# A change to a kernel

A Trainium2 kernel in raw Bass. Each change is traced through the code before it is run; then its result is given, and at the end why.

## The inputs

From the reference program:

~~~python
kernel_name = 'mk_seq_postln_d1_jaxref_r8_bc5ac0'
_drawn_inputs = setup_inputs
def setup_inputs(seed: int=0):
    np.random.seed(seed)
    _w = jnp.asarray
    def _L0_attn_setup():
        import jax, jax.numpy as jnp
        import numpy as np
        B, S, E, H = (2, 256, 512, 32)
        D = E // H
        ROPE_BASE = 10000.0
        MASK_VAL = -66504.0
        def _rope(x, cos, sin):
            x1, x2 = jnp.split(x, 2, axis=-1)
            return jnp.concatenate([x1 * cos - x2 * sin, x2 * cos + x1 * sin], axis=-1)
        key = jax.random.key(seed)
        k1, k2, k3, k4, k5 = jax.random.split(key, 5)
        return {'hidden_states': jax.random.normal(k1, (B, S, E), dtype=jnp.float32), 'qkv_w': jax.random.normal(k2, (E, 3 * E), dtype=jnp.float32) * 0.02, 'qkv_b': jax.random.normal(k3, (3 * E,), dtype=jnp.float32) * 0.02, 'out_w': jax.random.normal(k4, (E, E), dtype=jnp.float32) * 0.02, 'out_b': jax.random.normal(k5, (E,), dtype=jnp.float32) * 0.02}
    _L0_attn_in = _L0_attn_setup()
    def _L0_ffn_setup():
        import jax, jax.numpy as jnp
        import numpy as np
        NUM_EXPERTS = 8
        RANK = 32
        ALPHA = 16.0
        TOP_K = 2
        TEMPERATURE = 1.0
        GAMMA = 0.5
        SOFT_TOPK_TEMP = 0.5
        N_GRAM = 2
        EPS = 1e-06
        key = jax.random.key(seed)
        ks = jax.random.split(key, 6)
        d_in, d_out = (512, 512)
        Bsz, T = (4, 256)
        x = jax.random.normal(ks[0], (Bsz, T, d_in), dtype=jnp.float32)
        W = jax.random.normal(ks[1], (d_out, d_in), dtype=jnp.float32) / np.sqrt(d_in)
        b = jax.random.normal(ks[2], (d_out,), dtype=jnp.float32) * 0.01
        A = jax.random.normal(ks[3], (d_in, RANK), dtype=jnp.float32) / np.sqrt(d_in)
        Bmat = jax.random.normal(ks[4], (RANK, d_out), dtype=jnp.float32) * 0.01
        LiMEs = jax.random.normal(ks[5], (NUM_EXPERTS, RANK), dtype=jnp.float32) * 0.1
        return {'x': x, 'W': W, 'b': b, 'A': A, 'Bmat': Bmat, 'LiMEs': LiMEs}
    _L0_ffn_in = _L0_ffn_setup()
    _d = {'L0_attn_hidden_states': _L0_attn_in['hidden_states'], 'L0_attn_qkv_w': _L0_attn_in['qkv_w'], 'L0_attn_qkv_b': _L0_attn_in['qkv_b'], 'L0_attn_out_w': _L0_attn_in['out_w'], 'L0_attn_out_b': _L0_attn_in['out_b'], 'L0_ffn_W': _L0_ffn_in['W'], 'L0_ffn_b': _L0_ffn_in['b'], 'L0_ffn_A': _L0_ffn_in['A'], 'L0_ffn_Bmat': _L0_ffn_in['Bmat'], 'L0_ffn_LiMEs': _L0_ffn_in['LiMEs']}
    _x0 = _d['L0_attn_hidden_states']
    _d['L0_attn_hidden_states'] = jax.random.normal(jax.random.fold_in(jax.random.key(seed), 1), (2, 1024, 512), dtype=_x0.dtype)
    del _x0
    return _d
def setup_inputs(seed=0):
    import zlib
    import numpy as np
    out = dict(_drawn_inputs(seed))
    spreads = {}
    factors = {'L0_attn_qkv_w': 3.565,
     'L0_attn_qkv_b': 6.16,
     'L0_attn_out_w': 3.141,
     'L0_attn_out_b': 2.971,
     'L0_ffn_b': 8.0,
     'L0_ffn_A': 8.0,
     'L0_ffn_Bmat': 8.0,
     'L0_ffn_LiMEs': 8.0}
    for name, (base, spread) in spreads.items():
        noise = np.random.default_rng([zlib.crc32(name.encode()), seed]).standard_normal(out[name].shape)
        drawn = base * np.exp(spread * noise) if base else spread * noise
        out[name] = jnp.asarray(drawn.astype(out[name].dtype))
    for name, factor in factors.items():
        out[name] = (out[name] * factor).astype(out[name].dtype)
    return out
~~~

## The kernel

This version passes the check below. Parts that the changes do not touch are left out, as marked.

~~~python
import concourse.bass as bass
from concourse import mybir
from contextlib import ExitStack
F32, F32R, BF16 = mybir.dt.float32, mybir.dt.float32r, mybir.dt.bfloat16
ALU, ACT, AX = mybir.AluOpType, mybir.ActivationFunctionType, mybir.AxisListType
RMAX = bass.bass_isa.ReduceOp.max
P = 128
BATCH, SEQ, EMB, HEADS = 2, 1024, 512, 32
TOKENS = BATCH * SEQ
DIM = EMB // HEADS
HALF = DIM // 2
KT = EMB // P
HG = 4
GROUPS = BATCH * HEADS // HG
CHUNK = 512
PARTS = 3
ROWS = 6 * DIM
MASK = -66504.0
SCALE = DIM ** -0.5
LN_EPS = 1e-5
TILES = SEQ // P
# ... lines 22 to 27 stand in the diff
RCHUNKS = TOKENS // RC
STEPS = [(j, h) for j in range(TILES) for h in range(2) if 512 * (h + 1) > P * j]
NS = len(STEPS)
MSTEPS = [(7, 0), (4, 1), (7, 1), (5, 1), (6, 0), (6, 1), (0, 0), (5, 0), (2, 0), (4, 0), (3, 0), (1, 0)]
LEAD = 7
LAG = 2
PRING = 4
# ... lines 35 to 50 left out
def load_chunk(sp, early, ctx_scratch, recip_scratch, b, ts, p):
    for blk in range(KT):
        src = ctx_scratch[bass.ds(b * 8 + 2 * blk, 2), :, :, ts]
        sp.dma_start(early.ctx_raw[p][:, blk, :], src.rearrange("o h d t -> (o h d) t")).then_inc(early.c_loaded[p], 16)
        src = recip_scratch[bass.ds(b * 8 + 2 * blk, 2), :, ts].rearrange("o h t -> (o h) t")
        sp.dma_start(early.recip_b[p][:, blk, :], src.unsqueeze(1).to_broadcast([8, DIM, RC])).then_inc(early.c_loaded[p], 16)
def by_batch(scratch):
    return scratch.rearrange("(b g) h t -> b (g h t)", b=BATCH).rearrange("b (p f) -> p b f", p=P)
class Early:
    def __init__(self, nc, ctx):
        sb = lambda n, s, d=F32: ctx.enter_context(nc.sbuf_tensor(n, s, d))
        sem = lambda n: ctx.enter_context(nc.semaphore(n))
        self.wts = [(sb(f"{n}_hi", [P, KT, w], F32R), sb(f"{n}_lo", [P, KT, w], F32R)) for n, w in (("o", EMB), ("f", FFN))]
        self.w_raw = [sb("o_raw", [P, KT, EMB]), sb("f_raw", [P, KT, FFN])]
# ... lines 65 to 70 left out
def project_block(nc, t, qk_scratch, v_all, first, consts):
    ident, mask = consts
    xT, wqkv, bqk, bv, cos, sin2 = t["xT"], t["wqkv"], t["bqk"], t["bv"], t["cos"], t["sin2"]
    with ExitStack() as ctx:
        sb = lambda n, s, d=F32: ctx.enter_context(nc.sbuf_tensor(n, s, d))
        sem = lambda n: ctx.enter_context(nc.semaphore(n))
# ... lines 77 to 92 left out
        pair_ps = [ctx.enter_context(nc.psum_tensor(f"pair_ps{i}", [P, 2, 512], F32)) for i in range(2)]
        v_ps = [ctx.enter_context(nc.psum_tensor(f"v_ps{i}", [P, 512], F32)) for i in range(2)]
# ... lines 95 to 117 left out
        def _(sp):
# ... lines 119 to 127 left out
            sp.dma_start(v_bias[:, :], bv.partition_broadcast(P)).then_inc(tables_loaded, 16)
# ... lines 129 to 131 left out
            with sp.Fori(0, BATCH) as b:
                for c in range(2):
# ... lines 134 to 136 left out
                    sp.sem_inc(sp_gate, 1)
                    nxt = (2 * b + 1) * CHUNK if c == 0 else (2 - 2 * b) * CHUNK
                    sp.dma_start(x_raw[:, :, :], xT[:, :, bass.ds(nxt, CHUNK)]).then_inc(x_loaded, 16)
# ... lines 140 to 156 left out
        def _(act):
            for i in range(2):
                act.sem_inc(stored[i], 1)
            act.sem_inc(pair_free, 2)
            def split_w(i):
                act.wait_ge(w_loaded[i], 16)
                act.activation(w_hi[:, :, PIECES[i][0]:PIECES[i][1]], raw_piece(i), ACT.Copy).then_inc(w_hi_done, 1)
            split_w(0)
            act.wait_ge(x_head_loaded, 16)
            act.activation(x_hi[0][:, 0:KT // 2, :], x_raw[:, 0:KT // 2, :], ACT.Copy).then_inc(x_head_hi, 1)
            act.wait_ge(x_loaded, 16)
            act.activation(x_hi[0][:, KT // 2:, :], x_raw[:, KT // 2:, :], ACT.Copy).then_inc(x_hi_done, 1)
# ... lines 169 to 171 left out
            with act.Fori(0, BATCH) as b:
                for c in range(2):
                    for p in range(5):
                        m = 8 * b + 4 * c + p
                        if p < 4:
# ... lines 177 to 182 left out
                            act.sem_inc(pair_free, 1)
                        if p > 0:
                            act.wait_ge(rest_done, m)
                            act.activation(parts[(p - 1) % 2][:, 1], rest[:, :, :], ACT.Copy).then_inc(mid_done, 1)
                        if p < 4:
                            act.wait_ge(rot_done, m + 1)
                            act.wait_ge(stored[p % 2], STORES * (4 * b + 2 * c + p // 2) + 1)
                            act.activation(parts[p % 2][:, 0], rotated[p % 2][:, :, :], ACT.Copy).then_inc(hi_done, 1)
                        if p == X_TURN:
                            act.wait_ge(x_loaded, 16 * (2 * b + c) + 32)
                            act.activation(x_hi[1 - c][:, :, :], x_raw[:, :, :], ACT.Copy).then_inc(x_hi_done, 1)
        @block.vector
        def _(dve):
            dve.sem_inc(v_free, 2)
            dve.sem_inc(ab_free, 2)
            def split_w(n):
                lo, hi = PIECES[PIECE_ORDER[n]]
                dve.wait_ge(w_hi_done, n + 1)
                dve.tensor_tensor(w_lo[:, :, lo:hi], raw_piece(PIECE_ORDER[n]), w_hi[:, :, lo:hi].bitcast(F32),
                                  ALU.subtract).then_inc(w_lo_done, 1)
            split_w(0)
            for wait, ks in ((x_head_hi, slice(0, KT // 2)), (x_hi_done, slice(KT // 2, KT))):
                dve.wait_ge(wait, 1)
                last = dve.tensor_tensor(x_lo[0][:, ks, :], x_raw[:, ks, :], x_hi[0][:, ks, :].bitcast(F32), ALU.subtract)
            last.then_inc(x_lo_done, 1)
# ... lines 208 to 210 left out
            with dve.Fori(0, BATCH) as b:
                for c in range(2):
                    for p in range(5):
# ... lines 214 to 216 left out
                        if p < 4:
                            dve.wait_ge(ab_ready, 2 * m + 2)
                            dve.tensor_tensor(with_cos[:, :, :], ab[p % 2][:, :, :],
                                              cs.unsqueeze(1).to_broadcast([P, 2, CHUNK]), ALU.mult).then_inc(cos_done, 1)
                            dve.wait_ge(cos_done, m + 1)
                            dve.sem_inc(ab_free, 1)
                        if p == 4:
                            dve.wait_ge(lo_done, m - 1)
                        if p > 0:
                            dve.wait_ge(hi_done, m)
                            dve.tensor_tensor(rest[:, :, :], rotated[q][:, :, :], parts[q][:, 0], ALU.subtract).then_inc(rest_done, 1)
                        if p < 4:
                            dve.wait_ge(sin_done, 2 * m + 2)
                            dve.tensor_tensor(rotated[p % 2][:, :, :], with_cos[:, :, :], with_sin[p % 2][:, :, :],
                                              ALU.add).then_inc(rot_done, 1)
                        if p > 0:
                            dve.wait_ge(mid_done, m)
                            dve.tensor_tensor(parts[q][:, 2], rest[:, :, :], parts[q][:, 1], ALU.subtract).then_inc(lo_done, 1)
                        if p < 4:
                            dve.wait_ge(v_done, m + 1)
                            dst = v_all[:, bass.ds(8 * b, 8), 4 * c + p, :]
                            dve.tensor_tensor(dst, v_ps[p % 2][:, :].rearrange("p (g f) -> p g f", g=8),
                                              v_bias[:, :].rearrange("p (g f) -> p g f", g=8), ALU.add).then_inc(v_free, 1)
                        if p == X_TURN:
                            dve.wait_ge(x_hi_done, 2 * b + c + 2)
                            dve.tensor_tensor(x_lo[1 - c][:, :, :], x_raw[:, :, :], x_hi[1 - c][:, :, :].bitcast(F32),
                                              ALU.subtract).then_inc(x_lo_done, 1)
        @block.gpsimd
        def _(pool):
            pool.memset(ident[:, :], 0.0).then_inc(const_set, 1)
# ... lines 247 to 254 left out
            with pool.Fori(0, BATCH) as b:
                for c in range(2):
                    for p in range(4):
# ... lines 258 to 260 left out
                        for half in range(2):
                            pool.tensor_tensor(with_sin[p % 2][:, half, :], ab[p % 2][:, 1 - half, :],
                                               sin_t[:, half, c * CHUNK:(c + 1) * CHUNK], ALU.mult).then_inc(sin_done, 1)
# ... lines 264 to 266 left out
        def _(pe):
            with pe.Fori(0, BATCH) as b:
                for c in range(2):
                    pe.wait_ge(x_hi_done, 2 * b + c + 1)
                    terms = ((x_hi[c], w_hi), (x_lo[c], w_hi), (x_hi[c], w_lo))
                    for p in range(4):
# ... lines 273 to 275 left out
                        for half in range(2):
                            w0 = P * (2 * p + half)
                            for i, (xs, ws) in enumerate(terms):
                                if p == 0 and half == 0 and i == 1:
                                    pe.wait_ge(x_lo_done, 2 * b + c + 1)
                                for k in range(KT):
                                    last = pe.matmul(pair_ps[p % 2][:, half, :], ws[:, k, w0:w0 + P], xs[:, k, :],
# ... lines 283 to 286 left out
                        for i, (xs, ws) in enumerate(terms):
                            for k in range(KT):
                                last = pe.matmul(v_ps[p % 2][:, :], xs[:, k, P * p:P * p + P], ws[:, k, 2 * EMB:3 * EMB],
                                                 start=(i + k == 0), stop=(i == 2 and k == KT - 1))
                        last.then_inc(v_done, 1)
def attention_block(nc, t, qk_scratch, v_all, ctx_scratch, sum_scratch, recip_scratch, first, consts, early):
    with ExitStack() as ctx:
        sb = lambda n, s, d=F32: ctx.enter_context(nc.sbuf_tensor(n, s, d))
        sem = lambda n: ctx.enter_context(nc.semaphore(n))
        NR = ROWS + PARTS
        ident, mask = consts
# ... lines 298 to 309 left out
        st_ps = [ctx.enter_context(nc.psum_tensor(f"st_ps{i}", [P, 512], F32)) for i in range(3)]
        mx_ps = [ctx.enter_context(nc.psum_tensor(f"mx_ps{i}", [P, 512], F32)) for i in range(3)]
        o_ps = ctx.enter_context(nc.psum_tensor("o_ps", [P, 2, 512], F32))
        loaded = [first[2]] + [sem(f"loaded{i}") for i in range(1, RING)]
# ... lines 314 to 335 left out
        def mx_unit(g, s, h, extra=0):
            if isinstance(g, int) and g == -2:
                return 4 * (s - (NS - LEAD)) + h
            first = 4 * LEAD
# ... lines 340 to 347 left out
        def span(g, n=1):
            return slice(g, g + n) if isinstance(g, int) else bass.ds(g, n)
        @block.sync
        def _(sp):
            def body(g, r, k, on):
# ... lines 353 to 374 left out
                if isinstance(g, int) and g == GROUPS - 2:
                    for slot in range(RING):
                        sp.wait_ge(ctx_stored[slot], STORES * len(range(slot, GROUPS // BATCH, RING)) + 1)
                    sp.dma_start(early.sums[:, 0, :], by_batch(sum_scratch)[:, 0, :]).then_inc(early.sums_in, 16)
                if isinstance(g, int) and g == GROUPS - 1:
                    sp.wait_ge(early.recip_done, 1)
                    sp.dma_start(by_batch(recip_scratch)[:, 0, :], early.recips[:, 0, :]).then_inc(early.recip_out, 16)
                    sp.wait_ge(early.recip_out, 16)
# ... lines 383 to 389 left out
        def _(pool):
# ... lines 391 to 399 left out
            def body(g, r, k, on):
                for s in range(NS):
                    if s == 0 and on(1):
# ... lines 403 to 405 left out
                        pool.sem_inc(pool_gate, 1)
                        pool.tensor_copy(v_sb[(r + 1) % RING][:, :, :, 0:DIM], src).then_inc(v_staged, 1)
                    if s in DIAG and on(0):
                        for h in range(HG):
                            pool.wait_ge(exp_done, 4 * NS * g + (4 * s + h + 1))
                            pool.sem_inc(pool_gate, 1)
# ... lines 412 to 414 left out
                    if s == M_STEP + 1 and on(1):
# ... lines 416 to 419 left out
                        pool.sem_inc(pool_gate, 1)
                        pool.tensor_copy(m_parts[slot][:, 0, :], neg[:, :]).then_inc(m_rest, 1)
                        pool.wait_ge(m_rest, 3 * g + 4)
                        pool.tensor_tensor(neg_rest[:, :], neg[:, :], m_parts[slot][:, 0, :], ALU.subtract).then_inc(m_rest, 1)
                        pool.wait_ge(m_rest, 3 * g + 5)
                        pool.sem_inc(pool_gate, 1)
                        pool.tensor_copy(m_parts[slot][:, 1, :], neg_rest[:, :]).then_inc(m_rest, 1)
                        pool.wait_ge(m_rest, 3 * g + 6)
                        pool.tensor_tensor(m_parts[slot][:, 2, :], neg_rest[:, :], m_parts[slot][:, 1, :],
                                           ALU.subtract).then_inc(m_split, 1)
            turns(pool, body, -1, GROUPS)
        @block.scalar
        def _(act):
            for i in range(RING):
                act.sem_inc(ctx_stored[i], 1)
            act.wait_ge(fw_loaded, 32)
            for i, (hi, lo) in enumerate(wts):
                act.activation(hi[:, :, :], w_raw[i][:, :, :], ACT.Copy).then_inc(fw_hi, 1)
            def body(g, r, k, on):
                for s in range(NS):
                    if s == LAG and on(-1):
                        act.wait_ge(pv_done, NS * g)
                        act.activation(ctx_sb[(r - 1) % RING][:, 512:], o_ps[:, 1, :], ACT.Copy).then_inc(evac_done, 1)
                    if s == NS - 1 and on(0):
# ... lines 444 to 446 left out
                        act.activation(ctx_sb[r][:, 0:512], o_ps[:, 0, :], ACT.Copy).then_inc(evac_done, 1)
                    if on(0):
                        lo, hi = q_range(s)
                        w = hi - lo
                        for h in range(HG):
# ... lines 452 to 454 left out
                            act.activation(probs[s % PRING][:, h, 0:w], st_ps[(4 * s + h) % 3][:, 0:w], ACT.Exp,
                                           scale=SCALE).then_inc(exp_done, 1)
            turns(act, body, -1, GROUPS + 1)
        @block.vector
        def _(dve):
            def body(g, r, k, on):
                for s in range(NS):
                    if s == M_STEP and on(1):
                        n, bank = m_unit(g, r, on)
# ... lines 464 to 466 left out
                        dve.tensor_scalar(neg[:, :], mx_ps[bank][0:32, 0:P], -1.0, None, ALU.mult).then_inc(max_done, 1)
# ... lines 468 to 477 left out
                    for h in range(HG):
                        dve.wait_ge(mx_done, mx_unit(g, s, h) + 1)
                        bank = mx_bank(g, r, s, h)
                        slot = (r + d) % RING
                        dst = mx_a[slot][:, h, i:i + 1] if half == 0 else mx_b[:, h, i - 4:i - 3]
                        if diag:
                            dve.sem_inc(dve_gate, 1)
                            dve.tensor_tensor_reduce(out=scratch[bank][:, 0:w], in0=mx_ps[bank][:, 0:w], in1=mask[:, 512 - w:512],
                                                     scale=1.0, scalar=-3.0e38, op0=ALU.add, op1=ALU.max,
                                                     accum_out=dst).then_inc(max_done, 1)
                        else:
                            dve.reduce_max(dst, mx_ps[bank][:, 0:w], axis=AX.X).then_inc(max_done, 1)
            turns(dve, body, -2, GROUPS - 1)
            dve.wait_ge(early.sums_in, 16)
            dve.reciprocal(early.recips[:, 0, :], early.sums[:, 0, :]).then_inc(early.recip_done, 1)
        @block.tensor
        def _(pe):
            def score(g, r, s, h):
                j, half = STEPS[s]
                lo, hi = q_range(s)
                bank = st_ps[(4 * s + h) % 3]
# ... lines 499 to 509 left out
            def values(g, r, s):
# ... lines 511 to 514 left out
                if j == 0 and not (isinstance(g, int) and g == 0):
# ... lines 516 to 520 left out
                for h in range(HG):
                    last = pe.matmul(o_ps[32 * h:32 * h + 32, half, lo - 512 * half:hi - 512 * half],
                                     v_sb[r][:, j, h, :], probs[s % PRING][:, h, 0:hi - lo],
                                     start=(j == 0), stop=(j == (3 if half == 0 else 7)))
                last.then_inc(pv_done, 1)
            def body(g, r, k, on):
                for s in range(NS):
                    d, ms = (1, s + LEAD) if s < NS - LEAD else (2, s + LEAD - NS)
                    if s == 0 and isinstance(g, int) and g == 0:
# ... lines 530 to 534 left out
                    if s == M_STEP and on(1):
                        unit, bank = m_unit(g, r, on)
                        pe.wait_ge(comb_done, g + 2)
                        pe.wait_ge(max_done, unit - 2)
                        pe.transpose(mx_ps[bank][0:32, 0:P], mx_a[(r + 1) % RING][:, :, :].rearrange("p h i -> p (h i)"),
                                     ident[:, :]).then_inc(mx_done, 1)
                    for h in range(HG):
                        if on(0):
                            score(g, r, s, h)
                        if on(d):
                            maxima((r + d) % RING, mx_unit(g, s, h), mx_bank(g, r, s, h), ms, h)
                    if s >= LAG and on(0):
                        values(g, r, s - LAG)
# ... lines 548 to 554 stand in the diff
        sb = lambda n, s, d=F32: ctx.enter_context(nc.sbuf_tensor(n, s, d))
        sem = lambda n: ctx.enter_context(nc.semaphore(n))
        two = lambda n, s, d=F32: [sb(f"{n}{i}", s, d) for i in range(2)]
        x_rows, x_bias = two("x_rows", [P, 2, EMB]), two("x_bias", [P, 2, EMB])
        ctx_n = sb("ctx_n", [P, KT, 2, P])
        ctx_hi, ctx_lo = two("ctx_hi", [P, KT, 2, P], F32R), two("ctx_lo", [P, KT, 2, P], F32R)
        y_sb, n1 = two("y_sb", [P, 2, EMB]), two("n1", [P, 2, EMB])
        n1_bias = two("n1_bias", [P, 2, EMB])
        nt_hi, nt_lo = two("nt_hi", [P, KT, P], F32R), two("nt_lo", [P, KT, P], F32R)
        res = v_all[:, :, :, :].rearrange("p g j f -> p (g j f)").rearrange("p (c a e) -> p c a e", c=RCHUNKS, a=2)
        z_sb = sb("z_sb", [P, RCHUNKS, 2, RANK])
        h_sl = sb("h_sl", [P, RCHUNKS, EXPERTS])
        o_bias, f_bias = sb("o_bias", [P, EMB]), sb("f_bias", [P, EMB])
        lm = sb("lm", [P, EXPERTS, RANK])
        b_raw = sb("b_raw", [3 * RANK, EMB])
        b_parts = sb("b_parts", [3 * RANK, EMB], F32R)
# ... lines 571 to 586 stand in the diff
        biases_in, consts_in, eps_set = sem("biases_in"), sem("consts_in"), sem("eps_set")
        cn_done, ch_done, cl_done = sem("cn_done"), sem("ch_done"), sem("cl_done")
        a_done, y_done, bn_done, mv_done = sem("a_done"), sem("y_done"), sem("bn_done"), sem("mv_done")
        std_done, rstd_done, shift_done, n1_done = sem("std_done"), sem("rstd_done"), sem("shift_done"), sem("n1_done")
        xb_done, nb_done = sem("xb_done"), sem("nb_done")
        t_done, nh_done, nl_done = sem("t_done"), sem("nh_done"), sem("nl_done")
# ... lines 593 to 598 stand in the diff
        out_stored = [sem(f"out_stored{i}") for i in range(2)]
        block = ctx.enter_context(nc.Block())
        CL = (2 * KT + 1) * 16
        T0, T1 = 1, RCHUNKS - 1
        def turns(eng, body):
            for c in range(-1, T0):
                body(c, c % 2, c // 2, lambda d, c=c: 0 <= c + d < RCHUNKS)
            with eng.Fori(0, (T1 - T0) // 2) as it:
                for c in (T0, T0 + 1):
                    body(2 * it + c, c % 2, it + c // 2, lambda d: True)
            for c in range(T1, RCHUNKS + 1):
                body(c, c % 2, c // 2, lambda d, c=c: 0 <= c + d < RCHUNKS)
        span = lambda c, n=1: slice(c, c + n) if isinstance(c, int) else bass.ds(c, n)
        def d_bank(i):
            return a_ps[i][:, :] if i < 2 else f_ps[i - 2][:, 0, :]
        @block.sync
        def _(sp):
            def load_x(c, p):
                sp.dma_start(x_rows[p][:, :, :], t["x"][span(c), :, :].rearrange("o p (a e) -> (o p) a e", a=2))\
                    .then_inc(c_loaded[p], 16)
            def load(b, v):
                for p in range(2):
                    c = RCHUNKS // BATCH * b + 2 * v + p
                    sp.wait_ge(cn_done, c + 1)
                    sp.wait_ge(xb_done, c + 1)
                    lo = 2 * RC * v + RC * p
                    ts = slice(lo, lo + RC) if isinstance(v, int) else bass.ds(lo, RC)
                    load_chunk(sp, early, ctx_scratch, recip_scratch, b, ts, p)
                    load_x(c, p)
# ... lines 628 to 645 stand in the diff
                    sp.dma_start(out[bass.ds(2 * it + p, 1), :, :].rearrange("o p (a e) -> (o p) a e", a=2), n1[p][:, :, :])\
                        .then_inc(out_stored[p], 16)
            for p in range(2):
                sp.wait_ge(out_stored[p], 16 * RCHUNKS // 2 + 1)
# ... lines 650 to 656 stand in the diff
                    pool.wait_ge(c_loaded[q], CL * (k + ((p + 1) // 2 + 1)))
                    if on(-1):
                        pool.wait_ge(y_done, 2 * c)
                    for a in range(2):
                        ins = pool.tensor_tensor(x_bias[q][:, a, :], x_rows[q][:, a, :], o_bias[:, :], ALU.add)
# ... lines 662 to 688 stand in the diff
                    for a in range(2):
                        act.wait_ge(t_done, 2 * c + (a - 1))
                        act.activation(nt_hi[a][:, :, :], t_ps[a][:, :].rearrange("p (k q) -> p k q", k=KT), ACT.Copy)\
                            .then_inc(nh_done, 1)
                if on(1):
# ... lines 694 to 709 stand in the diff
                               ACT.Copy).then_inc(zpt_done, 1)
# ... lines 711 to 717 stand in the diff
            def link(ins):
                links[0] += 1
# ... lines 720 to 726 stand in the diff
                    dve.wait_ge(bn_done, 2 * c + (a + 1))
                    dve.sem_inc(dve_gate, 1)
                    dve.bn_aggr(mv[:, a, :], bn[:, a, :]).then_inc(mv_done, 1)
                dve.wait_ge(std_done, c + 1)
                dve.reciprocal(rstd[:, :], std[:, :]).then_inc(rstd_done, 1)
                dve.wait_ge(rstd_done, c + 1)
                dve.scalar_tensor_tensor(out=shift[:, :], in0=mv[:, :, 0], scalar=-1.0, in1=rstd[:, :], op0=ALU.mult,
                                         op1=ALU.mult).then_inc(shift_done, 1)
            def body(c, p, k, on):
                if on(-1):
                    for a in range(2):
                        dve.wait_ge(nh_done, 2 * c + (a - 1))
                        dve.tensor_tensor(nt_lo[a][:, :, :], t_ps[a][:, :].rearrange("p (k q) -> p k q", k=KT),
                                          nt_hi[a][:, :, :].bitcast(F32), ALU.subtract).then_inc(nl_done, 1)
                if on(1):
# ... lines 742 to 745 left out
                    dve.tensor_tensor(ctx_n[:, :, :, :].rearrange("p k a t -> p k t a"),
                                      ctx_raw[q][:, :, :].rearrange("p k (t a) -> p k t a", a=2),
                                      recip_b[q][:, :, :].rearrange("p k (t a) -> p k t a", a=2), ALU.mult)\
                        .then_inc(cn_done, 1)
                    if isinstance(c, int) and c == 0:
                        dve.wait_ge(early.sums_in, 32)
                        dve.reciprocal(early.recips[:, 1, :], early.sums[:, 1, :]).then_inc(early.recip_done, 1)
                    dve.wait_ge(ch_done, c + 2)
                    dve.tensor_tensor(ctx_lo[q][:, :, :, :], ctx_n[:, :, :, :], ctx_hi[q][:, :, :, :].bitcast(F32),
                                      ALU.subtract).then_inc(cl_done, 1)
                if on(0):
                    dve.wait_ge(xb_done, c + 3)
                    for a in range(2):
                        dve.wait_ge(a_done, 2 * c + (a + 1))
                        dve.tensor_tensor(y_sb[p][:, a, :], a_ps[a][:, :], x_bias[p][:, a, :], ALU.add).then_inc(y_done, 1)
# ... lines 761 to 766 stand in the diff
                    for a in range(2):
                        dve.wait_ge(f_done, 2 * c + (a - 1))
                        o = res[:, span(c - 1), a, :].rearrange("p o e -> p (o e)")
                        dve.tensor_tensor(o[:, 0:FH], f_ps[a][:, 0, 0:FH], n1_bias[q][:, a, 0:FH], ALU.add).then_inc(r_done, 1)
                        dve.tensor_tensor(o[:, FH:EMB], f_ps[a][:, 1, 0:EMB - FH], n1_bias[q][:, a, FH:EMB],
                                          ALU.add).then_inc(r_done, 1)
                        dve.tensor_copy(z_sb[:, span(c - 1), a, :].rearrange("p o e -> p (o e)"),
# ... lines 774 to 798 stand in the diff
                              ALU.subtract).then_inc(e_in, 1)
            dve.wait_ge(e_out, 1)
            link(dve.tensor_reduce(stat[:, :], prob[:, :, :], AX.X, ALU.add))
            link(dve.reciprocal(stat[:, :], stat[:, :]))
            link(dve.tensor_tensor(prob[:, :, :], prob[:, :, :], stat[:, :].unsqueeze(2).to_broadcast(per), ALU.mult))
            for c in range(RCHUNKS):
                ins = dve.max(top[:, c, :], prob[:, c, :])
            link(ins)
            dve.tensor_tensor(logits[:, :, :], prob[:, :, :], top[:, :, 1:2].to_broadcast(per), ALU.subtract).then_inc(e_in, 1)
            dve.wait_ge(e_out, 2)
            link(dve.tensor_scalar(gate[:, :, :], gate[:, :, :], 1.0, None, ALU.add))
            link(dve.reciprocal(gate[:, :, :], gate[:, :, :]))
            link(dve.tensor_tensor(weight[:, :, :], prob[:, :, :], gate[:, :, :], ALU.mult))
# ... lines 812 to 841 stand in the diff
                for i, (lhs, rhs) in enumerate(terms):
                    for k in range(KT):
                        last = pe.matmul(dst, lhs(k), rhs[:, k, col:col + width], start=(i + k == 0),
                                         stop=(i == 2 and k == KT - 1))
                return last
            def body(c, p, k, on):
                if on(-1):
                    q = 1 - p
                    for a in range(2):
                        pe.wait_ge(n1_done, 2 * c + (a - 1))
                        for kk in range(KT):
                            last = pe.transpose(t_ps[a][:, P * kk:P * kk + P], n1[q][:, a, P * kk:P * kk + P], ident[:, :])
                        last.then_inc(t_done, 1)
                if on(0):
                    pe.wait_ge(cl_done, c + 1)
                    for a in range(2):
                        hi = lambda kk: ctx_hi[p][:, kk, a, :]
                        lo = lambda kk: ctx_lo[p][:, kk, a, :]
                        split_product(a_ps[a][:, :], ((hi, o_hi), (lo, o_hi), (hi, o_lo))).then_inc(a_done, 1)
# ... lines 861 to 887 stand in the diff
        qk_scratch = [dram(f"{n}_scratch", [GROUPS, PARTS, DIM * HG, SEQ], BF16) for n in "qk"]
        ctx_scratch = dram("ctx_scratch", [GROUPS, HG, DIM, SEQ], F32)
        sum_scratch = dram("sum_scratch", [GROUPS, HG, SEQ], F32)
        recip_scratch = dram("recip_scratch", [GROUPS, HG, SEQ], F32)
        sb = lambda c, n, s, d: c.enter_context(nc.sbuf_tensor(n, s, d))
        with ExitStack() as early:
            v_all = sb(early, "v_all", [P, GROUPS, TILES, HG * DIM], F32)
            consts = sb(early, "ident", [P, P], F32), sb(early, "mask", [P, 512], F32)
            first = [sb(early, f"{n}_sb0", [P, HG, SEQ], BF16) for n in "qk"] + [early.enter_context(nc.semaphore("loaded0"))]
# ... lines 897 to 903 stand in the diff
    import concourse.bacc as bacc
    from concourse.bass_utils import run_bass_kernel_spmd
    c = np.ascontiguousarray
    x = np.asarray(L0_attn_hidden_states).reshape(TOKENS, EMB)
    rows = lambda w: c(np.asarray(w).reshape(KT, P, -1).transpose(1, 0, 2))
    def pairs(w):
        w = np.asarray(w).reshape(-1, 3, 2, 4, HG, 2, HALF)
        qk = w[:, 0:2].transpose(0, 1, 2, 5, 3, 6, 4).reshape(len(w), 2 * EMB)
        return qk, w[:, 2].reshape(len(w), EMB)
# ... lines 913 to 917 left out
    arrays = {
        "xT": rows(x.T), "x": c(x.reshape(RCHUNKS, P, 2 * EMB)),
        "wqkv": rows(np.concatenate([qk_w, v_w], axis=1)), "bqk": c(qk_b.reshape(8, P).T), "bv": c(v_b.reshape(-1)),
        "cos": cos, "sin2": np.stack([-sin, sin], axis=1),
        "wo": rows(L0_attn_out_w), "bo": c(np.asarray(L0_attn_out_b)),
        "wf": rows(np.concatenate([np.asarray(L0_ffn_W).T, np.asarray(L0_ffn_A)], axis=1)), "bf": c(np.asarray(L0_ffn_b)),
        "bmat": c(np.asarray(L0_ffn_Bmat)), "limes": c(np.asarray(L0_ffn_LiMEs).reshape(-1)),
# ... lines 925 to 927 left out
    out = nc.dram_tensor("out", (RCHUNKS, P, 2 * EMB), F32, kind="ExternalOutput").ap()
    build(nc, t, out)
    r = run_bass_kernel_spmd(nc, [arrays], core_ids=[0])
    return r.results[0]["out"].reshape(BATCH, SEQ, EMB)
~~~

## The check

Each version is built for the chip and then run in the instruction-level simulator with its race detector on. The run must end, and the outputs must be finite and agree with the reference within bounds. A version can fail by a data race, a semaphore race, a deadlock, NaN or inf, wrong values, a read of memory that it has not written, or a refusal by the build. The simulator fills memory that was never written with NaN and refuses most reads of bytes that still belong to an earlier tile.

## Change 1, to the kernel above

~~~diff
--- before.py
+++ after.py
@@ -22,6 +22,7 @@
 RING = 3
 EXPERTS, RANK = 8, 32
 SCALING = 16.0 / RANK
+GAMMA = 0.5
 FFN = EMB + RANK
 FH = FFN // 2
 RC = 2 * P
@@ -548,7 +549,7 @@
                     if s < LAG and on(-1):
                         values(g - 1, (r - 1) % RING, s - LAG + NS)
             turns(pe, body, -2, GROUPS + 1)
-def ffn_block(nc, t, v_all, ctx_scratch, sum_scratch, recip_scratch, first, ident, early, out):
+def ffn_block(nc, t, v_all, ctx_scratch, sum_scratch, recip_scratch, ident, early, out):
     (o_hi, o_lo), (f_hi, f_lo) = early.wts
     ctx_raw, recip_b, c_loaded = early.ctx_raw, early.recip_b, early.c_loaded
     with ExitStack() as ctx:
@@ -571,16 +572,16 @@
         eps = sb("eps", [P, 1])
         bn, mv = sb("bn", [P, 2, 6]), sb("mv", [P, 2, 2])
         std, rstd, shift = sb("std", [P, 2]), sb("rstd", [P, 2]), sb("shift", [P, 2])
-        big = first[1].bitcast(F32)[:, :, :].rearrange("p k (c e) -> p (k c) e", e=EXPERTS * RANK)
-        zpt = sb("zpt", [3 * RANK, 2 * RCHUNKS, P], F32R)
+        z_lm = sb("z_lm", [P, EXPERTS, RANK])
+        lm_diag = sb("lm_diag", [RCHUNKS * EXPERTS, RCHUNKS * RANK])
+        weight_t = sb("weight_t", [RCHUNKS * EXPERTS, P])
         route = lambda n: sb(n, [P, RCHUNKS, EXPERTS])
         d_sl, logits, prob, top, gate, weight = map(route, ("d_sl", "logits", "prob", "top", "gate", "weight"))
         stat = sb("stat", [P, RCHUNKS])
         peak, peak_all, coef = sb("peak", [P, 2]), sb("peak_all", [P, 2]), sb("coef", [P, 2])
-        p_mix = sb("p_mix", [P, RCHUNKS, RANK])
         zp = sb("zp", [P, RCHUNKS * 2, RANK])
-        zp_hi = sb("zp_hi", [P, RCHUNKS * 2, RANK], F32R)
-        zp_parts = sb("zp_parts", [P, RCHUNKS * 2, 3, RANK])
+        zp_parts = sb("zp_parts", [P, RCHUNKS * 2, 3, RANK], F32R)
+        zpt = sb("zpt", [3 * RANK, 2 * RCHUNKS, P], F32R)
         a_ps = [ctx.enter_context(nc.psum_tensor(f"a_ps{i}", [P, 512], F32)) for i in range(2)]
         t_ps = [ctx.enter_context(nc.psum_tensor(f"t_ps{i}", [P, 512], F32)) for i in range(2)]
         f_ps = [ctx.enter_context(nc.psum_tensor(f"f_ps{i}", [P, 2, 512], F32)) for i in range(2)]
@@ -593,6 +594,9 @@
         f_done, r_done = sem("f_done"), sem("r_done")
         chain, peak_done, reduced = sem("chain"), sem("peak_done"), sem("reduced")
         e_in, e_out = sem("e_in"), sem("e_out")
+        diag_zero, diag_in = sem("diag_zero"), sem("diag_in")
+        w_ready = sem("w_ready")
+        wt_done, wt_copied, mix_done = sem("wt_done"), sem("wt_copied"), sem("mix_done")
         zh_done, zp_ready, zt_done, zpt_done = sem("zh_done"), sem("zp_ready"), sem("zt_done"), sem("zpt_done")
         b_hi, b_ready = sem("b_hi"), sem("b_ready")
         d_done, dve_gate = sem("d_done"), sem("dve_gate3")
@@ -628,18 +632,22 @@
             load_x(0, 0)
             sp.dma_start(o_bias[:, :], t["bo"].partition_broadcast(P)).then_inc(biases_in, 16)
             sp.dma_start(f_bias[:, :], t["bf"].partition_broadcast(P)).then_inc(biases_in, 16)
+            sp.dma_start(lm[:, :, :], t["limes"].partition_broadcast(P).rearrange("p (e r) -> p e r", e=EXPERTS))\
+                .then_inc(biases_in, 16)
             load_x(1, 1)
             sp.dma_start(early.sums[:, 1, :], by_batch(sum_scratch)[:, 1, :]).then_inc(early.sums_in, 16)
             load(0, 1)
             sp.wait_ge(early.recip_done, 2)
             sp.dma_start(by_batch(recip_scratch)[:, 1, :], early.recips[:, 1, :]).then_inc(early.recip_out, 16)
-            sp.dma_start(lm[:, :, :], t["limes"].partition_broadcast(P).rearrange("p (e r) -> p e r", e=EXPERTS))\
-                .then_inc(consts_in, 16)
             for i in range(3):
                 sp.dma_start(b_raw[RANK * i:RANK * i + RANK, :], t["bmat"]).then_inc(consts_in, 16)
             sp.wait_ge(early.recip_out, 32)
             with sp.Fori(0, RCHUNKS // BATCH // 2) as v:
                 load(1, v)
+            sp.wait_ge(diag_zero, 1)
+            for c in range(RCHUNKS):
+                sp.dma_start(lm_diag[EXPERTS * c:EXPERTS * (c + 1), RANK * c:RANK * (c + 1)],
+                             t["limes"].rearrange("(e r) -> e r", e=EXPERTS)).then_inc(diag_in, 16)
             with sp.Fori(0, RCHUNKS // 2) as it:
                 for p in range(2):
                     sp.wait_ge(n1_done, 4 * it + (2 * RCHUNKS + 2 * p + 2))
@@ -650,7 +658,8 @@
         @block.gpsimd
         def _(pool):
             pool.sem_inc(xb_done, 2)
-            pool.wait_ge(biases_in, 32)
+            pool.memset(lm_diag[:, :], 0.0).then_inc(diag_zero, 1)
+            pool.wait_ge(biases_in, 48)
             def body(c, p, k, on):
                 if on(1):
                     q = 1 - p
@@ -662,27 +671,24 @@
                     ins.then_inc(xb_done, 1)
                 if on(0):
                     pool.wait_ge(n1_done, 2 * c + 2)
-                    pool.wait_ge(r_done, 7 * c + 7)
+                    pool.wait_ge(r_done, 9 * c + 6)
                     for a in range(2):
                         ins = pool.tensor_tensor(n1_bias[p][:, a, :], n1[p][:, a, :], f_bias[:, :], ALU.add)
                     ins.then_inc(nb_done, 1)
             turns(pool, body)
             pool.wait_ge(peak_done, 2)
             pool.partition_all_reduce(peak_all[:, :], peak[:, :], P, RMAX).then_inc(reduced, 1)
-            pool.wait_ge(zh_done, 1)
-            for i in (0, 2):
-                pool.tensor_copy(zp_parts[:, :, i, :], zp_hi[:, :, :].bitcast(F32)).then_inc(zp_ready, 1)
         @block.scalar
         def _(act):
             for i in range(2):
                 act.sem_inc(out_stored[i], 1)
-            def normalise(c, p):
+            def normalise(c, p, rows):
                 act.wait_ge(mv_done, 2 * c + 2)
                 act.wait_ge(eps_set, 1)
                 act.activation(std[:, :], mv[:, :, 1], ACT.Sqrt, bias=eps[:, 0:1]).then_inc(std_done, 1)
                 act.wait_ge(shift_done, c + 1)
                 for a in range(2):
-                    act.activation(n1[p][:, a, :], y_sb[p][:, a, :], ACT.Identity, scale=rstd[:, a:a + 1],
+                    act.activation(n1[p][:, a, :], rows(a), ACT.Identity, scale=rstd[:, a:a + 1],
                                    bias=shift[:, a:a + 1]).then_inc(n1_done, 1)
             def body(c, p, k, on):
                 if on(-1):
@@ -694,16 +700,17 @@
                     act.wait_ge(cn_done, c + 4)
                     act.activation(ctx_hi[1 - p][:, :, :, :], ctx_n[:, :, :, :], ACT.Copy).then_inc(ch_done, 1)
                 if on(0):
-                    normalise(c, p)
+                    normalise(c, p, lambda a: y_sb[p][:, a, :])
             turns(act, body)
-            act.wait_ge(consts_in, 64)
+            act.wait_ge(consts_in, 48)
             act.activation(b_parts[:, :], b_raw[:, :], ACT.Copy).then_inc(b_hi, 1)
             act.wait_ge(e_in, 1)
-            act.activation(prob[:, :, :], logits[:, :, :], ACT.Exp).then_inc(e_out, 1)
+            act.activation(prob[:, :, :], logits[:, :, :], ACT.Exp, scale=GAMMA).then_inc(e_out, 1)
             act.wait_ge(e_in, 2)
             act.activation(gate[:, :, :], logits[:, :, :], ACT.Exp, scale=-2.0).then_inc(e_out, 1)
             act.wait_ge(e_in, 3)
-            act.activation(zp_hi[:, :, :], zp[:, :, :], ACT.Copy).then_inc(zh_done, 1)
+            for i in (0, 2):
+                act.activation(zp_parts[:, :, i, :], zp[:, :, :], ACT.Copy).then_inc(zh_done, 1)
             for i in range(RCHUNKS // 2):
                 act.wait_ge(zt_done, i + 1)
                 act.activation(zpt[:, 4 * i:4 * i + 4, :], t_ps[i % 2][0:3 * RANK, :].rearrange("p (j q) -> p j q", j=4),
@@ -711,7 +718,7 @@
             with act.Fori(0, RCHUNKS // 2) as it:
                 for p in range(2):
                     act.wait_ge(out_stored[p], 16 * it + 1)
-                    normalise(2 * it + (RCHUNKS + p), p)
+                    normalise(2 * it + (RCHUNKS + p), p, lambda a: d_bank(2 * p + a))
         @block.vector
         def _(dve):
             links = [0]
@@ -720,7 +727,7 @@
                 ins.then_inc(chain, 1)
                 dve.wait_ge(chain, links[0])
             dve.sem_inc(cn_done, 2)
-            dve.sem_inc(r_done, 14)
+            dve.sem_inc(r_done, 18)
             dve.memset(eps[:, :], LN_EPS).then_inc(eps_set, 1)
             def statistics(c):
                 for a in range(2):
@@ -761,6 +768,10 @@
                         dve.wait_ge(y_done, 2 * c + (a + 1))
                         dve.bn_stats(bn[:, a, :], y_sb[p][:, a, :]).then_inc(bn_done, 1)
                     statistics(c)
+                if isinstance(c, int) and c == RCHUNKS:
+                    dve.wait_ge(b_hi, 1)
+                    dve.tensor_tensor(b_parts[2 * RANK:, :], b_raw[2 * RANK:, :], b_parts[2 * RANK:, :].bitcast(F32),
+                                      ALU.subtract).then_inc(b_ready, 1)
                 if on(-1):
                     q = 1 - p
                     dve.wait_ge(nb_done, c)
@@ -774,25 +785,22 @@
                                         f_ps[a][:, 1, EMB - FH:FH]).then_inc(r_done, 1)
                     dve.tensor_tensor(h_sl[:, span(c - 1), :].rearrange("p o e -> p (o e)"), f_ps[1][:, 0, 0:EXPERTS],
                                       f_bias[:, 0:EXPERTS], ALU.add).then_inc(r_done, 1)
+                    dve.wait_ge(r_done, 9 * c + 9)
+                    dve.tensor_tensor(z_lm[:, :, :], f_ps[1][:, 1, EMB - FH:FH].unsqueeze(1).to_broadcast([P, EXPERTS, RANK]),
+                                      lm[:, :, :], ALU.mult).then_inc(r_done, 1)
+                    dve.wait_ge(r_done, 9 * c + 17)
+                    dve.tensor_reduce(d_sl[:, span(c - 1), :].rearrange("p o e -> p (o e)"), z_lm[:, :, :], AX.X,
+                                      ALU.add).then_inc(r_done, 1)
             turns(dve, body)
-            dve.wait_ge(consts_in, 64)
-            dve.wait_ge(r_done, 7 * RCHUNKS + 14)
-            full = [P, RCHUNKS, EXPERTS, RANK]
-            link(dve.tensor_tensor(big[:, :, :].rearrange("p c (e r) -> p c e r", e=EXPERTS),
-                                   z_sb[:, :, 1, :].unsqueeze(2).to_broadcast(full),
-                                   lm[:, :, :].unsqueeze(1).to_broadcast(full), ALU.mult))
-            link(dve.tensor_reduce(d_sl[:, :, :], big[:, :, :].rearrange("p c (e r) -> p c e r", e=EXPERTS), AX.X, ALU.add))
+            dve.wait_ge(r_done, 9 * RCHUNKS + 18)
             dve.tensor_reduce(peak[:, 0:1], h_sl[:, :, :], AX.XY, ALU.max, apply_absolute_value=True).then_inc(peak_done, 1)
             dve.tensor_reduce(peak[:, 1:2], d_sl[:, :, :], AX.XY, ALU.max, apply_absolute_value=True).then_inc(peak_done, 1)
-            dve.wait_ge(b_hi, 1)
-            dve.tensor_tensor(b_parts[2 * RANK:, :], b_raw[2 * RANK:, :], b_parts[2 * RANK:, :].bitcast(F32),
-                              ALU.subtract).then_inc(b_ready, 1)
             dve.wait_ge(reduced, 1)
             link(dve.tensor_scalar(coef[:, :], peak_all[:, :], 1e-6, None, ALU.max))
             link(dve.reciprocal(coef[:, :], coef[:, :]))
-            link(dve.tensor_scalar(prob[:, :, :], d_sl[:, :, :], coef[:, 1:2], 0.5, ALU.mult, ALU.mult))
-            link(dve.tensor_scalar(logits[:, :, :], h_sl[:, :, :], coef[:, 0:1], 0.5, ALU.mult, ALU.mult))
-            link(dve.tensor_tensor(logits[:, :, :], logits[:, :, :], prob[:, :, :], ALU.add))
+            link(dve.tensor_scalar(prob[:, :, :], d_sl[:, :, :], coef[:, 1:2], None, ALU.mult))
+            link(dve.scalar_tensor_tensor(out=logits[:, :, :], in0=h_sl[:, :, :], scalar=coef[:, 0:1], in1=prob[:, :, :],
+                                          op0=ALU.mult, op1=ALU.add))
             per = [P, RCHUNKS, EXPERTS]
             link(dve.reduce_max(stat[:, :], logits[:, :, :], axis=AX.X))
             dve.tensor_tensor(logits[:, :, :], logits[:, :, :], stat[:, :].unsqueeze(2).to_broadcast(per),
@@ -812,30 +820,26 @@
             link(dve.tensor_reduce(stat[:, :], weight[:, :, :], AX.X, ALU.add))
             link(dve.tensor_scalar(stat[:, :], stat[:, :], 1e-9, None, ALU.add))
             link(dve.reciprocal(stat[:, :], stat[:, :]))
-            link(dve.tensor_tensor(weight[:, :, :], weight[:, :, :], stat[:, :].unsqueeze(2).to_broadcast(per), ALU.mult))
-            full = [P, RCHUNKS, RANK, EXPERTS]
-            mixed = big[:, :, :].rearrange("p c (r e) -> p c r e", e=EXPERTS)
-            link(dve.tensor_tensor(mixed, weight[:, :, :].unsqueeze(2).to_broadcast(full),
-                                   lm[:, :, :].rearrange("p e r -> p r e").unsqueeze(1).to_broadcast(full), ALU.mult))
-            link(dve.tensor_reduce(p_mix[:, :, :], mixed, AX.X, ALU.add))
+            dve.tensor_tensor(weight[:, :, :], weight[:, :, :], stat[:, :].unsqueeze(2).to_broadcast(per), ALU.mult)\
+                .then_inc(w_ready, 1)
+            dve.wait_ge(wt_done, 1)
+            dve.tensor_copy(weight_t[:, :], t_ps[0][0:RCHUNKS * EXPERTS, 0:P]).then_inc(wt_copied, 1)
+            dve.wait_ge(mix_done, 1)
+            mix = t_ps[1][:, 0:RCHUNKS * RANK].rearrange("p (c r) -> p c r", c=RCHUNKS)
             for a in range(2):
-                ins = dve.scalar_tensor_tensor(out=zp[:, a::2, :], in0=z_sb[:, :, a, :], scalar=SCALING, in1=p_mix[:, :, :],
+                ins = dve.scalar_tensor_tensor(out=zp[:, a::2, :], in0=z_sb[:, :, a, :], scalar=SCALING, in1=mix,
                                                op0=ALU.mult, op1=ALU.mult)
             ins.then_inc(e_in, 1)
             dve.wait_ge(e_in, 3)
             dve.wait_ge(zh_done, 1)
-            dve.tensor_tensor(zp_parts[:, :, 1, :], zp[:, :, :], zp_hi[:, :, :].bitcast(F32), ALU.subtract).then_inc(zp_ready, 1)
+            dve.tensor_tensor(zp_parts[:, :, 1, :], zp[:, :, :], zp_parts[:, :, 0, :].bitcast(F32), ALU.subtract)\
+                .then_inc(zp_ready, 1)
             with dve.Fori(0, RCHUNKS // 2) as it:
                 for p in range(2):
-                    c = 2 * it + (RCHUNKS + p)
                     for a in range(2):
-                        bank = d_bank(2 * p + a)
                         dve.wait_ge(d_done, 4 * it + (2 * p + a + 1))
-                        dve.tensor_tensor(y_sb[p][:, a, :], bank, res[:, bass.ds(2 * it + p, 1), a, :]
-                                          .rearrange("p o e -> p (o e)"), ALU.add).then_inc(y_done, 1)
-                        dve.wait_ge(y_done, 2 * c + (a + 1))
-                        dve.bn_stats(bn[:, a, :], y_sb[p][:, a, :]).then_inc(bn_done, 1)
-                    statistics(c)
+                        dve.bn_stats(bn[:, a, :], d_bank(2 * p + a)).then_inc(bn_done, 1)
+                    statistics(2 * it + (RCHUNKS + p))
         @block.tensor
         def _(pe):
             def split_product(dst, terms, width=EMB, col=0):
@@ -861,27 +865,45 @@
                 if on(-1):
                     for a in range(2):
                         pe.wait_ge(nl_done, 2 * c + (a - 1))
-                        pe.wait_ge(r_done, 7 * c + (4 * a + 3))
+                        pe.wait_ge(r_done, 9 * c + (5 * a + 3))
                         hi = lambda kk: nt_hi[a][:, kk, :]
                         lo = lambda kk: nt_lo[a][:, kk, :]
                         for half in range(2):
                             last = split_product(f_ps[a][:, half, 0:FH], ((hi, f_hi), (lo, f_hi), (hi, f_lo)), FH, FH * half)
                         last.then_inc(f_done, 1)
             turns(pe, body)
+            def rows(n):
+                if n >= 4:
+                    pe.wait_ge(n1_done, 2 * RCHUNKS + n - 3)
+                pe.matmul(d_bank(n % 4), ident[:, :], res[:, n // 2, n % 2, :], start=True, stop=False)
+            def gated(n):
+                pe.wait_ge(zpt_done, n // 4 + 1)
+                pe.matmul(d_bank(n % 4), zpt[:, n, :], b_parts[:, :], start=False, stop=True).then_inc(d_done, 1)
+            pe.wait_ge(r_done, 9 * RCHUNKS + 18)
+            for n in range(4):
+                rows(n)
+            pe.wait_ge(w_ready, 1)
+            pe.transpose(t_ps[0][0:RCHUNKS * EXPERTS, 0:P], weight[:, :, :].rearrange("p c e -> p (c e)"), ident[:, :])\
+                .then_inc(wt_done, 1)
+            pe.wait_ge(diag_in, 16 * RCHUNKS)
+            pe.wait_ge(wt_copied, 1)
+            pe.matmul(t_ps[1][:, 0:RCHUNKS * RANK], weight_t[:, :], lm_diag[:, :], start=True, stop=True).then_inc(mix_done, 1)
             pe.wait_ge(b_ready, 1)
-            pe.wait_ge(zp_ready, 3)
-            for i in range(RCHUNKS // 2):
-                if i >= 2:
-                    pe.wait_ge(zpt_done, i - 1)
-                for j in range(4):
-                    last = pe.transpose(t_ps[i % 2][0:3 * RANK, P * j:P * j + P],
-                                        zp_parts[:, 4 * i + j, :, :].rearrange("p i r -> p (i r)"), ident[:, :])
-                last.then_inc(zt_done, 1)
-            for n in range(2 * RCHUNKS):
-                pe.wait_ge(zpt_done, n // 4 + 1)
-                if n >= 4:
-                    pe.wait_ge(y_done, 2 * RCHUNKS + n - 3)
-                pe.matmul(d_bank(n % 4), zpt[:, n, :], b_parts[:, :], start=True, stop=True).then_inc(d_done, 1)
+            pe.wait_ge(zh_done, 2)
+            pe.wait_ge(zp_ready, 1)
+            for i in range(RCHUNKS // 2 + 1):
+                if i < RCHUNKS // 2:
+                    if i >= 2:
+                        pe.wait_ge(zpt_done, i - 1)
+                    for j in range(4):
+                        last = pe.transpose(t_ps[i % 2][0:3 * RANK, P * j:P * j + P],
+                                            zp_parts[:, 4 * i + j, :, :].rearrange("p i r -> p (i r)").bitcast(F32), ident[:, :])
+                    last.then_inc(zt_done, 1)
+                if i > 0:
+                    for n in range(4 * i - 4, 4 * i):
+                        if n >= 4:
+                            rows(n)
+                        gated(n)
 def build(nc, t, out):
     with ExitStack() as ctx:
         dram = lambda n, s, d: nc.dram_tensor(n, s, d, kind="Internal").ap()
@@ -897,7 +919,7 @@
             project_block(nc, t, qk_scratch, v_all, first, consts)
             prepared = Early(nc, early)
             attention_block(nc, t, qk_scratch, v_all, ctx_scratch, sum_scratch, recip_scratch, first, consts, prepared)
-            ffn_block(nc, t, v_all, ctx_scratch, sum_scratch, recip_scratch, first, consts[0], prepared, out)
+            ffn_block(nc, t, v_all, ctx_scratch, sum_scratch, recip_scratch, consts[0], prepared, out)
 def kernel(L0_attn_hidden_states, L0_attn_qkv_w, L0_attn_qkv_b, L0_attn_out_w, L0_attn_out_b, L0_ffn_W, L0_ffn_b,
            L0_ffn_A, L0_ffn_Bmat, L0_ffn_LiMEs):
     import numpy as np
~~~

### Trace

1. Hunks in order.
- `GAMMA = 0.5` is added; `ffn_block` loses `first`.
- Buffers: `big`, `p_mix` and `zp_hi` go; `z_lm`, `lm_diag` and `weight_t` arrive; `zp_parts` becomes F32R.
- Semaphores `diag_zero`, `diag_in`, `w_ready`, `wt_done`, `wt_copied` and `mix_done` are new.
- sync: the `lm` load moves to `biases_in` (48); `consts_in` falls to 48; eight `lm_diag` loads follow `diag_zero`.
- gpsimd: memset of `lm_diag`; wait `9 * c + 6`; the `zp_parts` copies leave.
- scalar: `normalise` takes `rows`; Exp has `scale=GAMMA`; two `zp_parts` copies; the final normalise reads `d_bank`.
- vector: `r_done` seed 18, nine increments a chunk; `b_ready` moves into body 8; the mix goes through PE; the tail only runs `bn_stats` and `statistics`.
- tensor: `rows(n)` adds `res` through `ident`, `gated(n)` closes the group, and transposes and products now share one loop.

2. Sizes. RC = 256, so RCHUNKS = 2048 / 256 = 8 and RCHUNKS // 2 = 4. Per partition `z_lm` is 1024 B, `lm_diag` 1024 B and `weight_t` 512 B; `p_mix` (1024 B) and `zp_hi` (2048 B) go. Net 512 B less, so space does not bite.

3. Does `r_done` still count right? Each chunk gives 2 × 3 for the `a` loop, plus `h_sl`, `z_lm` and `d_sl`: 9. In body c the chunk c-1 begins at 18 + 9(c-1) = 9c + 9, which is the wait before `z_lm`: the previous `d_sl` has ended. After `z_lm` the count is 9c + 17, the wait before the reduce. For c = 1 these are 18 and 26; for c = 8, 81 and 89, ending at 90 = `9 * RCHUNKS + 18`. PE's wait for bank a concerns chunk c-2, which begins at 9c: `9 * c + 3` covers the reads of `f_ps[0]`, and 9c + 8 covers three more, `h_sl` and `z_lm`. gpsimd's 9c + 6 covers both `n1_bias` slices. All agree.

4. Is `lm` loaded before `z_lm` reads it? DVE waits `nb_done`, which gpsimd raises only after `pool.wait_ge(biases_in, 48)`, the full sum of three DMAs. Closed. `lm_diag` is zeroed first, then `sp.wait_ge(diag_zero, 1)`, then eight disjoint blocks; PE waits `diag_in` 128, again the full sum.

5. Could the moved `b_ready` block deadlock in body 8? DVE runs `nt_lo` for body 8 first, then waits `b_hi`. ACT reaches `b_parts` after its own body 8, which needs `t_done` 16, raised by PE's transposes after `n1_done` 16. Nothing there needs DVE's later lines, so it goes through.

6. New operands. `z_lm` has one PSUM input and one SBUF input, and so has the `zp` product with `mix`. The transpose of `weight` is [128, 64] into `t_ps[0][0:64, 0:128]`. The mix product has K = 64 and writes 256 fp32 columns, inside one bank. The four `d_bank` groups lie in separate banks, so `start=True` in one does not clear another's bits; the Trainium skill, in "PSUM — Partial Sum Buffer", limits that clearing to the bank of the output.

7. Are the first `rows(0..3)` safe against old readers of those banks? PE waits `r_done` 90. DVE raised it after all reads of `f_ps`, and after waiting `y_done` for the reads of `a_ps`. Ordered. The later reuse waits `n1_done` ≥ 16 + n - 3: for n = 4 that is 17, meaning ACT has normalised from bank 0. The bn read precedes that through `mv_done`. So the threshold is sound for the race.

8. Can that threshold be reached? The body phases raise `n1_done` to 16 (2 × 8), agreeing with sync's first tail wait `4 * it + (2 * RCHUNKS + 2 * p + 2)` = 18 for a full chunk. Value 17 comes only from the first activation of `normalise(2 * it + (RCHUNKS + p), ...)` in ACT's tail Fori.

9. What precedes that Fori on ACT? The Python loop `for i in range(RCHUNKS // 2)` with `act.wait_ge(zt_done, i + 1)`: four copies, the last needing `zt_done` ≥ 4. The loop is printed whole, and the Fori follows it. ACT is strict FIFO, as the Trainium skill states in "PSUM — Partial Sum Buffer", and its waits stand in its own stream.

10. PE by hand, with `for i in range(RCHUNKS // 2 + 1)`:
- i = 0: transposes 0–3, `zt_done` 1; no products.
- i = 1: transposes 4–7, `zt_done` 2; `gated(0..3)` wait `zpt_done` 1, raise `d_done` to 4.
- i = 2: `zpt_done` ≥ 1 passes, transposes 8–11, `zt_done` 3; then n = 4 calls `rows(4)`, which waits `n1_done` ≥ 17.
- i = 3, whose transposes would raise `zt_done` to 4, comes after that in PE's stream.

11. ACT meanwhile copies i = 0, 1, 2 (`zt_done` 1, 2, 3 arrive), giving `zpt_done` 3, then waits `zt_done` ≥ 4 at i = 3. PE waits for `n1_done` 17 from ACT, past that wait. Each holds the other.

12. Could another engine break the ring? DVE can run `bn_stats` for chunk 8, since `d_done` is 4, and raise `bn_done` and `mv_done`, but then waits `std_done`, also raised by ACT's normalise. No other printed line increments `zt_done`, and `n1_done` is raised only in `normalise`. The old code did not meet this: all four transpose rounds preceded the products, and reuse waited on DVE's `y_done`.

13. Remaining places. `zp_parts` slot 0 is written first by ACT and DVE waits `zh_done` 1; PE waits `zh_done` 2 and `zp_ready` 1. The `mix` read from `t_ps[1]` ends before `e_in` 3, hence before the transposes. `scale=GAMMA` replaces the two 0.5 factors, because both terms of the sum had the same factor. No value fault appears.

14. Weighing. The ring in steps 8–12 holds on every schedule: PE at `rows(4)` and ACT at the fourth `zpt` copy. No earlier race, unwritten read or certain refusal was found. The forecast is a hang.

Verdict before the run: it deadlocks (chance of passing: 3 in 100).

### Result

The version deadlocked.

~~~text
DeadlockException: Deadlock detected!
simulate(): machine quiescent with 43 timeline(s) still parked — deadlock:
  core 0 I-7858: parked on SemWait { wait: SyncWait { sync_type: semaphore, id: 194, ant_name: Some("zt_done"), wait_mode: sem_ge_imm, wait_value: Some(4), wait_reg: None }, receive_overhead_ns: 8 }
  core 0 I-8303: parked on SemWait { wait: SyncWait { sync_type: semaphore, id: 170, ant_name: Some("std_done"), wait_mode: sem_ge_reg, wait_value: None, wait_reg: Some("DVE_tmp_8300") }, receive_overhead_ns: 7 }
  core 0 I-8754: parked on SemWait { wait: SyncWait { sync_type: semaphore, id: 173, ant_name: Some("n1_done"), wait_mode: sem_ge_imm, wait_value: Some(17), wait_reg: None }, receive_overhead_ns: 29 }
[cut]
~~~

## Trying a fix

Steps 8 to 12 found this fault. The message shows ACT parked on `zt_done` 4, PE on `n1_done` 17 in `rows(4)`, and DVE likely on `std_done` in `statistics`; its list is cut. PE must issue the fourth transpose round before `rows(4)`, so products must trail by two rounds.

~~~diff
--- before.py
+++ after.py
@@ -892,5 +892,5 @@
             pe.wait_ge(zh_done, 2)
             pe.wait_ge(zp_ready, 1)
-            for i in range(RCHUNKS // 2 + 1):
+            for i in range(RCHUNKS // 2 + 2):
                 if i < RCHUNKS // 2:
                     if i >= 2:
@@ -900,6 +900,6 @@
                                             zp_parts[:, 4 * i + j, :, :].rearrange("p i r -> p (i r)").bitcast(F32), ident[:, :])
                     last.then_inc(zt_done, 1)
-                if i > 0:
-                    for n in range(4 * i - 4, 4 * i):
+                if i > 1:
+                    for n in range(4 * i - 8, 4 * i - 4):
                         if n >= 4:
                             rows(n)
~~~

At i = 3 PE raises `zt_done` to 4 before `rows(4)`, so ACT can finish its copies and raise `n1_done` to 17. The loop still covers products 0 to 15, with i running to 5. Transposes need only `zpt_done` 1 and 2, which ACT supplies without products. No buffer grows. The remaining risk is a race or wrong value in the tail, never reached before; the orders through `mv_done` and `n1_done` look complete. Chance of passing: 88 in 100.

The patched version passed the check.

The run confirms that the ring is gone: products trailing by two rounds let the tail finish, with no race and values within bounds; it was not run on a chip. The patch cures the fault and keeps the shared loop. It changes the order of the early products too: products 0 to 3 need only `zpt_done` 1, yet now stand behind the third transpose round as well. The two hunks ran only together, so neither is proven alone.

## Why change 1 failed

The rule comes from the code: in each engine's own stream, the wait stands before the increment that the other engine needs. Before the change, every transpose round stood in front of the products, and PE's reuse of a bank waited on DVE's `y_done`, which DVE raised without ACT's tail `normalise` for the first two products only; from the third on DVE had first to pass the `std_done` wait in `statistics`. That closed no ring, because ACT's copies needed no transpose that stood behind a product. A chip would hang too, as the waits are real semaphore waits; not run.

The trace in hindsight. The forecast of a hang was right. Steps 10 and 11 decided it, with 8 and 9 supplying the threshold and the four-trip loop, and step 12 had named DVE's wait. Recounted: `r_done` ends at 18 + 72 = 90, and the net space is 2560 - 3072 = -512 B. The first result leaves open what steps 6, 7 and 13 say of the tail past the hang; the patched version keeps those lines unchanged and passed, which supports them in the simulator only.

To carry over. When one engine's separate loops are merged into a software pipeline, check for each wait in it whether the increment it needs, directly or through a further engine, comes only after a wait for something that this engine issues later.
